# A change to a kernel

A Trainium2 kernel in raw Bass. Each change is traced through the code before it is run; then its result is given, and at the end why.

## The inputs

From the reference program:

~~~python
kernel_name = 'mk_seq_preln_d1_jaxref_r8_8495e8'
~~~

The reference program's inputs, by name, type and shape:

~~~text
L0_attn_x: float32 [4, 1024, 256]
L0_attn_z: float32 [4, 256, 256]
L0_attn_W_bc: float32 [128, 256]
L0_attn_W_dt: float32 [256, 64]
L0_attn_b_dt: float32 [256]
L0_attn_A_log: float32 [256, 32]
L0_attn_D_param: float32 [256]
L0_ffn_conv_w: float32 [256, 2]
L0_ffn_Wq: float32 [256, 128]
L0_ffn_Wk: float32 [256, 128]
L0_ffn_Wv: float32 [256, 256]
L0_ffn_Wg: float32 [256, 256]
L0_ffn_router_w: float32 [16, 16, 2]
L0_ffn_Wout: float32 [256, 256]
~~~

## The kernel

This version passes the check below. Parts that the changes do not touch are left out, as marked.

~~~python
import math
from contextlib import ExitStack
import concourse.bass as bass
from concourse import mybir
F32 = mybir.dt.float32
BF16 = mybir.dt.bfloat16
ALU = mybir.AluOpType
ACT = mybir.ActivationFunctionType
AX = mybir.AxisListType
B, L, D, N, R = 4, 1024, 256, 32, 64
P = 128
EPS = 1e-5
LT = L // P
TC = 32
TS = 16
CHUNKS = L // TC
SUBS = TC // TS
GROUPS = 4
GD = D // GROUPS
DQ, DG = 4, D // 4
UNIT_DG = 4
UNITS = DG // UNIT_DG
STEPS = SUBS * GROUPS
UNITS_PER_STEP = UNITS // STEPS
TERMS = 6
PARTS = 3
MOVING_PART = (0, 0, 0, 1, 1, 2)
COPIES = ((0, 3), (3, 2), (5, 1))
STATION_PART = (0, 1, 2, 0, 1, 0)
ROWS = DQ * TERMS * B
QROWS = TERMS * B
DU_COLS = TC // 4 * D
BANK = 512
H, HK, HV = 16, 8, 16
DK = H * HK
TURNS = 4
COL_V, COL_K = 0, D
COL_DIFF = COL_K + TURNS * DK
COL_Q = COL_DIFF + H
COL_G = COL_Q + DK
WCOLS = COL_G + D
ROPE_BASE = 10000.0
def sub(t, p0, n, off, *dims, pstep=1):
    a = t[p0:p0 + 1]
    return bass.AP(a.tensor, a.offset + off, [[a.ap[0][0] * pstep, n], *[list(d) for d in dims]])
def dram(t, off, *dims):
    return bass.AP(t.tensor, off, [list(d) for d in dims])
def build(nc, x, W_bc, W_dt, b_dt, A_log, D_param, conv_w, Wq, Wk, Wv, Wg, router_w, Wout, out):
    ctx = ExitStack()
    with ctx:
        def sb(name, shape, dt=F32):
            return ctx.enter_context(nc.sbuf_tensor(name, shape, dt))
        def sem(name):
            return ctx.enter_context(nc.semaphore(name))
        def scratch(name, shape, dt):
            return nc.dram_tensor(name, shape, dt).ap()
# ... lines 57 to 62 left out
        SLOT = 1024
        NSLOT = 24
        arena = sb("arena", [P, NSLOT * SLOT])
        def slot(i, n=1):
            return arena[:, i * SLOT:(i + n) * SLOT]
        CHUNK_ELEMS = D * TC
# ... lines 69 to 78 left out
        ident = sb("ident", [P, P])
# ... lines 80 to 82 left out
        psum = ctx.enter_context(nc.psum_tensor("psum", [P, 8 * BANK], F32))
        def bank(i, n=1):
            return psum[:, i * BANK:(i + n) * BANK]
        names = """own_made b_filled a_sta_zeroed c_sta_zeroed carried wv_sum wv_mean
            wv_centred weights_loaded ident_zeroed ident_ready zeros_ready wT_psum wT_ready a_exp a_neg a_hi
            a_res a_mid a_stored a_sta_loaded ones_ready stats_done var_done veps_ready rstd_ready xn_ready
            xnT_psum xnT_ready dT_psum dT_ready dtr_psum bc_psum dtr_ready c_ready dt_psum sp_abs sp_exp sp_ln delta_ready
            du_ready dhi_ready dres_ready dmid_ready dlo_ready uhi_ready ures_ready umid_ready ulo_ready
            bhi_ready bres_ready bmid_ready blo_ready xd_ready base_ready half_ready args_ready exp_done
            b_ready carry_ready decay_reset scan_done contract_done cpad_ready y_evac fw_loaded
            rd_ready wvT_psum wvT_ready wvd_psum wvd_ready tables_ready f_turned f_turn
            f_x1 f_stats f_aggr f_veps f_rstd f_shift
            f_xn f_xnT f_tap f_conv f_xcT f_proj_v f_proj_q f_proj_k0 f_proj_k1 f_proj_k23 f_proj_g f_q f_g f_df f_th
            f_qk_prod f_qkd f_ind f_eq f_cnt f_rcp f_sm f_wt f_cf f_av f_av_sum f_sq f_sumsq f_wt2 f_gvar f_seed
            f_square f_slope f_newton f_root f_factor f_gscaled f_gated f_gT_psum f_gT f_outp f_evac""".split()
        S = {n: sem(n) for n in names}
        x_loaded = [sem(f"x_loaded{k}") for k in range(2)]
        b_stored = [sem(f"b_stored{k}") for k in range(2)]
        base_stored = [sem(f"base_stored{k}") for k in range(2)]
        delta_stored = [sem(f"delta_stored{k}") for k in range(2)]
        du_stored = [sem(f"du_stored{k}") for k in range(2)]
        md_loaded = [sem(f"md_loaded{k}") for k in range(2)]
        mu_loaded = [sem(f"mu_loaded{k}") for k in range(2)]
        y_stored = [sem(f"y_stored{k}") for k in range(2)]
        f_loaded = [sem(f"f_loaded{k}") for k in range(2)]
        out_stored = [sem(f"out_stored{k}") for k in range(2)]
        x_t = [slot(0), slot(1)]
# ... lines 110 to 139 left out
        FY = 6
        fy = [slot(i) for i in range(FY)]
# ... lines 142 to 149 left out
        AV_TMP = (None, 13 * SLOT, 12 * SLOT + 512, 12 * SLOT + 256)
# ... lines 151 to 155 left out
        fout = [slot(21), slot(22)]
        def before(lt, k):
            return (lt - k) // 2
        def piped(eng, start, step, peeled=1, tail=2):
            start()
            for lt in range(2 * peeled):
                step(lt, lt % 2, lt, tail)
            with eng.Fori(peeled, (LT - tail) // 2) as it:
                for k in range(2):
                    step(2 * it + k, k, 2 * peeled, tail)
            for lt in range(LT - tail, LT):
                step(lt, lt % 2, 2 * peeled, LT - 1 - lt)
        def settle(eng):
            eng.wait_ge(S["weights_loaded"], 16 * 5)
        fw_t = delta_mov[0][:, :].bitcast(F32)
        fs_t = delta_mov[1][:, :].bitcast(F32)
        LH = B * H
        PAIR_OFF = (0, 4 * H, 7 * H, 9 * H)
        PAIRS_LH = 10 * H
        O_OUT = 2 * WCOLS
        O_WVT, O_CONV = O_OUT + 2 * D, O_OUT + 4 * D
        O_ROUTE, O_ROUTE_DIFF, O_RD = O_CONV + 4, O_CONV + 8, O_CONV + 12
        O_COS, O_SIN, O_HALF = O_RD + 32, O_RD + 48, O_RD + 64
        w_all = fw_t[:, 0:2 * WCOLS]
        w_out = fw_t[:, O_OUT:O_OUT + 2 * D]
# ... lines 181 to 188 left out
        O_IND, O_WT, O_EQ, O_CF, O_SUM, O_FACTOR, O_TURN = 192, 320, 448, 608, 768, 896, 2048
# ... lines 190 to 213 left out
        SCALE = HK ** -0.5
        NEWTON = 3
        FLOADS = 7
        def m_done(eng):
            for k in range(2):
                eng.wait_ge(y_stored[k], 16 * 4 * (CHUNKS // 2))
        def dims(t, off, *d):
            return sub(t, 0, P, off, *d)
        def load_f_weights(eng):
            ld = lambda dst, src: eng.dma_start(dst, src).then_inc(S["fw_loaded"], 16)
            wv = w_all.rearrange("p (h n) -> p h n", h=2)
            for w, o, n in ((Wq, COL_Q, DK), (Wk, COL_K + 3 * DK, DK), (Wv, COL_V, D), (Wg, COL_G, D)):
                ld(wv[:, :, o:o + n], w.rearrange("(h p) n -> p h n", p=P))
            ld(w_out.rearrange("p (h n) -> p h n", h=2), Wout.rearrange("(h p) n -> p h n", p=P))
            ld(conv.rearrange("p (h n) -> p h n", h=2), conv_w.rearrange("(h p) n -> p h n", p=P))
            ld(rt.rearrange("p (h n) -> p h n", h=2),
               dram(router_w, 0, (2, P), (2 * P, 2), (1, 2)))
        def f_load(eng, lt, k):
            for tile, source in ((fraw[k], y_d), (fbase[k], base_d)):
                eng.dma_start(tile.rearrange("p (b d) -> p b d", b=B),
                              dram(source, lt * (P * D), (D, P), (L * D, B), (1, D))).then_inc(f_loaded[k], 16)
        def phase_f_sync(eng):
            def load(lt):
                eng.wait_ge(S["f_x1"], lt - 1)
                f_load(eng, lt, lt % 2)
            load(2)
            m_done(eng)
            load(3)
            for lt in range(LT):
                if lt + 4 < LT:
                    load(lt + 4)
                eng.wait_ge(S["f_evac"], 2 * lt + 2)
                eng.dma_start(dram(out, lt * (P * D), (D, P), (L * D, B), (1, D)),
                              fout[lt % 2].rearrange("p (b d) -> p b d", b=B)).then_inc(out_stored[lt % 2], 16)
            for k in range(2):
                eng.wait_ge(out_stored[k], 16 * (LT // 2))
        def rope_table(pool, turn):
            for i in range(HK // 2):
                f = turn / ROPE_BASE ** (2 * i / HK)
                o = turn * (HK // 2) + i
                pool.memset(cos_t[:, o:o + 1], math.cos(f))
                ins = pool.memset(sin_t[:, o:o + 1], math.sin(f))
            ins.then_inc(S["tables_ready"], 1)
        def constants(pool):
            pool.memset(fhalf, -0.5)
            pool.memset(feq[:, PAIR_OFF[3]:PAIRS_LH], 1.0)
            pool.memset(fcnt[:, 3 * H:4 * H], 1.0).then_inc(S["tables_ready"], 1)
# ... lines 261 to 274 left out
        def turned_keys(pool, turn):
# ... lines 276 to 281 left out
                pool.wait_ge(S["tables_ready"], B + 1)
            for dst, table in ((turn_c, O_COS), (turn_s, O_SIN)):
                pool.tensor_tensor(dst.rearrange("p (a h i) -> p a h i", a=2, i=hk), keys,
                                   dims(fw_t, table + turn * hk, (0, 2), (0, 2 * H), (1, hk)), ALU.mult)\
                    .then_inc(S["f_turn"], 1)
            pool.wait_ge(S["f_turn"], 2 * turn)
            pool.tensor_tensor(mine(0), half(turn_c, 0), half(turn_s, 1), ALU.add)
            pool.tensor_tensor(mine(1), half(turn_c, 1), half(turn_s, 0), ALU.subtract).then_inc(S["f_turned"], 1)
        def phase_f_pool(pool):
            def x1(lt):
                pool.wait_ge(f_loaded[lt % 2], 32 * (lt // 2 + 1))
                if lt >= FY:
                    pool.wait_ge(S["f_outp"], lt - FY + 1)
                pool.tensor_tensor(fy[lt % FY], fraw[lt % 2], fbase[lt % 2], ALU.add).then_inc(S["f_x1"], 1)
            def rstds(lt):
                pool.wait_ge(S["f_veps"], lt + 1)
                if lt >= 2:
                    pool.wait_ge(S["f_xn"], lt - 1)
                pool.tensor_tensor(frstd[lt % 2], fveps, fhalf, ALU.pow).then_inc(S["f_rstd"], 1)
            def gates(lt):
                pool.wait_ge(S["f_factor"], lt + 1)
                pool.wait_ge(S["f_g"], 2 * lt + 2)
                g = fg[lt % 2].rearrange("p (c e) -> p c e", e=HV)
                pool.tensor_tensor(g, g, dims(fs_t, O_FACTOR, (1, LH), (0, HV)), ALU.mult).then_inc(S["f_gscaled"], 1)
            def values(lt):
                o = fo[lt % 2]
                for m in range(1, B):
                    pool.wait_ge(S["f_av"], B * lt + m + 1)
                    if m > 1:
                        pool.wait_ge(S["f_av_sum"], 3 * lt + m - 1)
                    n = (B - m) * D
                    pool.tensor_tensor(o[:, 0:n], o[:, 0:n], arena[:, AV_TMP[m]:AV_TMP[m] + n], ALU.add)\
                        .then_inc(S["f_av_sum"], 1)
            x1(0)
            x1(1)
            for i in range(-2, LT + 1):
                if i + 2 < LT:
                    rstds(i + 2)
                if 2 <= i + 3 < LT:
                    x1(i + 3)
                if 0 <= i - 1 < LT:
                    gates(i - 1)
                if 0 <= i < LT:
                    values(i)
        def routing_columns(pe):
            pe.wait_ge(S["fw_loaded"], 16 * FLOADS)
            pe.wait_ge(S["exp_done"], CHUNKS * UNITS)
            for a in range(2):
                for h in range(2):
                    tr = nc.tensor.transpose(bank(4)[:, (a * 2 + h) * P:(a * 2 + h + 1) * P],
                                             w_all[:, h * WCOLS + COL_V + a * P:h * WCOLS + COL_V + (a + 1) * P],
                                             ident[:, :])
            tr.then_inc(S["wvT_psum"], 1)
            pe.wait_ge(S["wvT_ready"], 1)
            pe.wait_ge(S["rd_ready"], 4)
            for h in range(2):
                for a in range(2):
                    mm = nc.tensor.matmul(bank(5)[:, h * H:(h + 1) * H], wvT[:, (a * 2 + h) * P:(a * 2 + h + 1) * P],
                                          rd[:, a * H:(a + 1) * H], start=(a == 0), stop=(a == 1))
            mm.then_inc(S["wvd_psum"], 1)
        K1_DF, K0_DF = 3 * DK, 3 * DK + H
        K3_DF, K2_AT = DK, DK + H
        def phase_f_pe(pe):
            def transposes(lt):
                pe.wait_ge(S["f_xn"], lt + 1)
                if lt:
                    pe.wait_ge(S["f_conv"], 2 * lt)
                    pe.wait_ge(S["f_tap"], 2 * lt)
                for h in range(2):
                    for b in range(B):
                        o = (h * B + b) * P
                        tr = nc.tensor.transpose(psum[:, o:o + P], fxn[:, b * D + h * P:b * D + (h + 1) * P],
                                                 ident[:, :])
                    tr.then_inc(S["f_xnT"], 1)
            def project(lt, b, at, col, n):
                for h in range(2):
                    xc = fxcT[lt % 2][:, (h * B + b) * P:(h * B + b + 1) * P]
                    mm = nc.tensor.matmul(psum[:, at:at + n], xc, w_all[:, h * WCOLS + col:h * WCOLS + col + n],
                                          start=(h == 0), stop=(h == 1))
                return mm
            def queries(lt):
                pe.wait_ge(S["f_xcT"], lt + 1)
                if lt == 0:
                    pe.wait_ge(S["wvd_ready"], 1)
                    pe.wait_ge(S["wv_centred"], 1)
                    pe.wait_ge(S["f_turned"], TURNS - 1)
                else:
                    pe.wait_ge(S["f_g"], 2 * lt - 1)
                for b in range(B):
                    mm = project(lt, b, 4 * BANK + (B - 1 - b) * DK, COL_Q, DK)
                mm.then_inc(S["f_proj_q"], 1)
            def keys_0(lt):
                if lt:
                    pe.wait_ge(S["f_g"], 2 * lt)
                project(lt, 0, 5 * BANK, COL_K, 4 * DK).then_inc(S["f_proj_k0"], 1)
            def keys_1(lt):
                pe.wait_ge(S["f_q"], lt + 1)
                project(lt, 1, 4 * BANK, COL_K + DK, 3 * DK + H)
                project(lt, 0, 4 * BANK + K0_DF, COL_DIFF, H).then_inc(S["f_proj_k1"], 1)
            def keys_23(lt):
                pe.wait_ge(S["f_qk_prod"], B * lt + 1)
                project(lt, 3, 5 * BANK, COL_K + 3 * DK, DK + H)
                project(lt, 2, 5 * BANK + K2_AT, COL_K + 2 * DK, 2 * DK + H).then_inc(S["f_proj_k23"], 1)
            def gates_01(lt):
                pe.wait_ge(S["f_qk_prod"], B * lt + 2)
                pe.wait_ge(S["f_df"], 2 * lt + 1)
                for b in (0, 1):
                    mm = project(lt, b, 4 * BANK + (1 - b) * D, COL_G, D)
                mm.then_inc(S["f_proj_g"], 1)
            def gates_23(lt):
                pe.wait_ge(S["f_qk_prod"], B * lt + 4)
                pe.wait_ge(S["f_df"], 2 * lt + 2)
                for b in (2, 3):
                    mm = project(lt, b, 5 * BANK + (3 - b) * D, COL_G, D)
                mm.then_inc(S["f_proj_g"], 1)
            def values(lt):
                if lt:
                    pe.wait_ge(S["f_av"], B * lt)
                for b in range(B):
                    mm = project(lt, b, 2 * BANK + b * D, COL_V, D)
                mm.then_inc(S["f_proj_v"], 1)
            def gate_transposes(lt):
                pe.wait_ge(S["f_gated"], lt + 1)
                if lt:
                    pe.wait_ge(S["f_evac"], 2 * lt)
                else:
                    pe.wait_ge(S["y_evac"], CHUNKS)
                for h in range(2):
                    for p in range(B):
                        o = 6 * BANK + (h * B + B - 1 - p) * P
                        tr = nc.tensor.transpose(psum[:, o:o + P], fgt[:, p * D + h * P:p * D + (h + 1) * P],
                                                 ident[:, :])
                    tr.then_inc(S["f_gT_psum"], 1)
            def output(lt):
                pe.wait_ge(S["f_gT"], 2 * lt + 2)
                for half in range(2):
                    nc.tensor.matmul(bank(6 + half), ident[:, :], fy[lt % FY][:, half * BANK:(half + 1) * BANK],
                                     start=True, stop=False, skip_group_check=True)
                for b in range(B):
                    for h in range(2):
                        mm = nc.tensor.matmul(psum[:, 6 * BANK + b * D:6 * BANK + (b + 1) * D],
                                              fgT[:, (h * B + b) * P:(h * B + b + 1) * P],
                                              w_out[:, h * D:(h + 1) * D], start=False, stop=(h == 1),
                                              skip_group_check=True)
                mm.then_inc(S["f_outp"], 1)
            for i in range(-1, LT + 2):
                main, ahead, done = 0 <= i < LT, i + 1 < LT, 0 <= i - 2
                if done:
                    gate_transposes(i - 2)
                if main:
                    keys_23(i)
                if ahead:
                    transposes(i + 1)
                if main:
                    gates_01(i)
                    gates_23(i)
# ... lines 438 to 444 left out
        def copy_routing_columns(act):
            act.wait_ge(S["wvT_psum"], 1)
            nc.scalar.copy(wvT, bank(4)).then_inc(S["wvT_ready"], 1)
            act.wait_ge(S["wvd_psum"], 1)
            nc.scalar.copy(dims(fw_t, COL_DIFF, (WCOLS, 2), (1, H)),
                           bank(5)[:, 0:2 * H].rearrange("p (a h) -> p a h", a=2)).then_inc(S["wvd_ready"], 1)
        def phase_f_act(act):
            def normalise(lt):
                act.wait_ge(S["f_shift"], lt + 1)
                if lt:
                    act.wait_ge(S["f_xnT"], 2 * lt)
                for b in range(B):
                    ins = nc.scalar.activation(fxn[:, b * D:(b + 1) * D], fy[lt % FY][:, b * D:(b + 1) * D],
                                               ACT.Identity, bias=fshift[lt % 2][:, b:b + 1],
                                               scale=frstd[lt % 2][:, b:b + 1])
                ins.then_inc(S["f_xn"], 1)
            def taps(lt):
                for h in range(2):
                    act.wait_ge(S["f_xnT"], 2 * lt + h + 1)
                    nc.scalar.activation(fxc[:, h * BANK:(h + 1) * BANK], bank(h), ACT.Copy,
                                         scale=conv[:, 2 * h + 1:2 * h + 2]).then_inc(S["f_tap"], 1)
            def conv_silu(lt):
                act.wait_ge(S["f_conv"], 2 * lt + 2)
                if lt >= 2:
                    act.wait_ge(S["f_proj_g"], 2 * (lt - 2) + 2)
                nc.scalar.activation(fxcT[lt % 2], fxc, ACT.Silu).then_inc(S["f_xcT"], 1)
            def query_silu(lt):
                act.wait_ge(S["f_proj_q"], lt + 1)
                if lt:
                    act.wait_ge(S["f_qk_prod"], B * lt)
                nc.scalar.activation(fq, bank(4), ACT.Silu).then_inc(S["f_q"], 1)
            def routing(lt):
                act.wait_ge(S["f_proj_k1"], lt + 1)
# ... lines 478 to 480 left out
                act.wait_ge(S["f_qk_prod"], B * lt + 2)
                nc.scalar.copy(fdf[:, 2 * H:4 * H], bank(4)[:, K1_DF:K1_DF + 2 * H]).then_inc(S["f_df"], 1)
                act.wait_ge(S["f_proj_k23"], lt + 1)
                nc.scalar.copy(fdf[:, 0:2 * H].rearrange("p (a h) -> p a h", a=2),
# ... lines 485 to 489 left out
                nc.scalar.activation(fabs, fabs, ACT.Tanh).then_inc(S["f_th"], 1)
            def gate_silu(lt, half):
                act.wait_ge(S["f_proj_g"], 2 * lt + half + 1)
                if lt >= 2 and half == 0:
                    act.wait_ge(S["f_gated"], lt - 1)
                nc.scalar.activation(fg[lt % 2][:, (1 - half) * BANK:(2 - half) * BANK], bank(4 + half), ACT.Silu)\
                    .then_inc(S["f_g"], 1)
            def squares(lt):
                act.wait_ge(S["f_av_sum"], 3 * lt + 3)
                if lt:
                    act.wait_ge(S["f_sumsq"], lt)
                nc.scalar.activation(fsq, fo[lt % 2], ACT.Square).then_inc(S["f_sq"], 1)
            def gT_copies(lt):
                for h in range(2):
                    act.wait_ge(S["f_gT_psum"], 2 * lt + h + 1)
                    if lt and h == 0:
                        act.wait_ge(S["f_outp"], lt)
                    nc.scalar.copy(fgT[:, h * BANK:(h + 1) * BANK], bank(6 + h)).then_inc(S["f_gT"], 1)
            def evacuate(lt):
                act.wait_ge(S["f_outp"], lt + 1)
                if lt >= 2:
                    act.wait_ge(out_stored[lt % 2], 16 * (lt // 2))
                for half in range(2):
                    nc.scalar.copy(fout[lt % 2][:, half * BANK:(half + 1) * BANK], bank(6 + half))\
                        .then_inc(S["f_evac"], 1)
            for i in range(-1, LT + 2):
                main, ahead, done = 0 <= i < LT, i + 1 < LT, 0 <= i - 2
                if ahead:
                    normalise(i + 1)
                if done:
                    gT_copies(i - 2)
                if main:
                    routing(i)
                if ahead:
                    taps(i + 1)
                if main:
                    gate_silu(i, 0)
                    gate_silu(i, 1)
                if ahead:
                    conv_silu(i + 1)
                if done:
                    evacuate(i - 2)
                if ahead:
                    query_silu(i + 1)
                if main:
                    squares(i)
        def phase_f_dve(dve):
            V = nc.vector
            def centre_v_columns():
                dve.wait_ge(S["fw_loaded"], 16 * FLOADS)
                dve.wait_ge(S["wvT_psum"], 1)
                wv_heads = dims(fw_t, COL_V, (WCOLS, 2), (HV, H), (1, HV))
                head_means = dims(fs_t, O_SUM, (H, 2), (1, H), (0, HV))
                V.tensor_reduce(fsum[0][:, 0:2 * H].rearrange("p (a h) -> p a h", a=2), wv_heads, AX.X, ALU.add)\
                    .then_inc(S["wv_sum"], 1)
                dve.wait_ge(S["wv_sum"], 1)
                V.tensor_scalar(fsum[0][:, 0:2 * H], fsum[0][:, 0:2 * H], 1.0 / HV, None, ALU.mult)\
                    .then_inc(S["wv_mean"], 1)
                dve.wait_ge(S["wv_mean"], 1)
                V.tensor_tensor(wv_heads, wv_heads, head_means, ALU.subtract).then_inc(S["wv_centred"], 1)
            def statistics(lt):
                dve.wait_ge(S["f_x1"], lt + 1)
                for b in range(B):
                    ins = V.bn_stats(fstats[:, 6 * b:6 * b + 6], fy[lt % FY][:, b * D:(b + 1) * D])
                ins.then_inc(S["f_stats"], 1)
                dve.wait_ge(S["f_stats"], lt + 1)
                nc.vector.memset(pacer[:, :], 0.0)
                for b in range(B):
                    ins = V.bn_aggr(fmv[:, 2 * b:2 * b + 2], fstats[:, 6 * b:6 * b + 6])
                ins.then_inc(S["f_aggr"], 1)
                dve.wait_ge(S["f_aggr"], lt + 1)
                V.tensor_scalar(fveps, fmv[:, 1:8:2], EPS, None, ALU.add).then_inc(S["f_veps"], 1)
            def shift(lt):
                dve.wait_ge(S["f_rstd"], lt + 1)
                V.scalar_tensor_tensor(out=fshift[lt % 2], in0=fmv[:, 0:7:2], scalar=-1.0, in1=frstd[lt % 2],
                                       op0=ALU.mult, op1=ALU.mult).then_inc(S["f_shift"], 1)
            def conv_tap(lt, h):
                dve.wait_ge(S["f_tap"], 2 * lt + h + 1)
                later = fxc[:, h * BANK + P:(h + 1) * BANK]
                V.scalar_tensor_tensor(out=later, in0=bank(h)[:, 0:3 * P], scalar=conv[:, 2 * h:2 * h + 1],
                                       in1=later, op0=ALU.mult, op1=ALU.add).then_inc(S["f_conv"], 1)
            K_AT = (5 * BANK, 4 * BANK, 5 * BANK + K2_AT, 5 * BANK)
            def qk_product(lt, m):
                if m == 0:
                    dve.wait_ge(S["f_q"], lt + 1)
                dve.wait_ge(S[("f_proj_k0", "f_proj_k1", "f_proj_k23", "f_proj_k23")[m]], lt + 1)
                if m == 2:
                    dve.wait_ge(S["f_df"], 2 * lt + 2)
                n, o = (B - m) * DK, PAIR_OFF[m] * HK
                V.tensor_tensor(fprod[:, o:o + n], fq[:, 0:n], psum[:, K_AT[m]:K_AT[m] + n], ALU.mult)\
                    .then_inc(S["f_qk_prod"], 1)
            def qk_sums(lt):
                dve.wait_ge(S["f_qk_prod"], B * lt + B)
                V.tensor_reduce(fqkd, fprod.rearrange("p (c e) -> p c e", e=HK), AX.X, ALU.add)\
                    .then_inc(S["f_qkd"], 1)
            def indicator(lt):
                dve.wait_ge(S["f_df"], 2 * lt + 2)
                V.tensor_scalar(find, fdf, 0.0, None, ALU.is_gt).then_inc(S["f_ind"], 1)
            def same_choice(lt, m):
                dve.wait_ge(S["f_ind"], lt + 1)
                n, o = B - m, PAIR_OFF[m]
                V.tensor_tensor(feq[:, o:o + n * H].rearrange("p (l h) -> p l h", h=H),
                                find[:, 0:n * H].rearrange("p (l h) -> p l h", h=H),
                                dims(fs_t, O_IND + (B - 1 - m) * H, (0, n), (1, H)), ALU.is_equal)\
                    .then_inc(S["f_eq"], 1)
            def count(lt, m):
                n, o = (B - m) * H, PAIR_OFF[m]
                dve.wait_ge(S["f_eq"], 3 * lt + min(m + 1, 3))
                if m > 1:
                    dve.wait_ge(S["f_cnt"], 3 * lt + m - 1)
                V.tensor_tensor(fcnt[:, 0:n], feq[:, 0:n] if m == 1 else fcnt[:, 0:n], feq[:, o:o + n], ALU.add)\
                    .then_inc(S["f_cnt"], 1)
            def best_score(lt):
                dve.wait_ge(S["f_th"], 2 * lt + 2)
                V.tensor_scalar(fsm, fabs, 0.5 * SCALE, 0.5 * SCALE, ALU.mult, ALU.add).then_inc(S["f_sm"], 1)
            def one_over_count(lt):
                dve.wait_ge(S["f_cnt"], 3 * lt + 3)
                V.reciprocal(frcp, fcnt).then_inc(S["f_rcp"], 1)
            def weight(lt):
                dve.wait_ge(S["f_rcp"], lt + 1)
                dve.wait_ge(S["f_sm"], lt + 1)
                V.tensor_tensor(fwt[lt % 2], fsm, frcp, ALU.mult).then_inc(S["f_wt"], 1)
            def coefficients(lt):
                dve.wait_ge(S["f_qkd"], lt + 1)
                dve.wait_ge(S["f_eq"], 3 * lt + 3)
                V.tensor_tensor(fcf, feq, fqkd, ALU.mult).then_inc(S["f_cf"], 1)
            def av_product(lt, m):
                if m == 0:
                    dve.wait_ge(S["f_cf"], lt + 1)
                    dve.wait_ge(S["f_proj_v"], lt + 1)
                    if lt:
                        dve.wait_ge(S["f_av_sum"], 3 * lt)
                n = B - m
                dst = arena[:, AV_TMP[m]:AV_TMP[m] + n * D] if m else fo[lt % 2]
                V.tensor_tensor(dst.rearrange("p (l h e) -> p l h e", l=n, e=HV),
                                dims(fs_t, O_CF + PAIR_OFF[m], (H, n), (1, H), (0, HV)),
                                dims(psum, 2 * BANK + m * D, (0, n), (HV, H), (1, HV)), ALU.mult)\
                    .then_inc(S["f_av"], 1)
            def sums_of_squares(lt):
                dve.wait_ge(S["f_sq"], lt + 1)
                V.tensor_reduce(fsum[lt % 2], fsq.rearrange("p (c e) -> p c e", e=HV), AX.X, ALU.add)\
                    .then_inc(S["f_sumsq"], 1)
            def weight_squared(lt):
                dve.wait_ge(S["f_wt"], lt + 1)
                V.scalar_tensor_tensor(out=fwt2, in0=fwt[lt % 2], scalar=1.0 / HV, in1=fwt[lt % 2],
                                       op0=ALU.mult, op1=ALU.mult).then_inc(S["f_wt2"], 1)
            def variance(lt):
                dve.wait_ge(S["f_wt2"], lt + 1)
                dve.wait_ge(S["f_sumsq"], lt + 1)
                V.tensor_tensor(fgv, fsum[lt % 2], fwt2, ALU.mult).then_inc(S["f_gvar"], 1)
            def variance_eps(lt):
                dve.wait_ge(S["f_gvar"], 2 * lt + 1)
                V.tensor_scalar(fgv, fgv, EPS, None, ALU.add).then_inc(S["f_gvar"], 1)
            v_bits, y_bits = fgv.bitcast(mybir.dt.int32), fgr.bitcast(mybir.dt.int32)
            def seed_shift(lt):
                dve.wait_ge(S["f_gvar"], 2 * lt + 2)
                V.tensor_scalar(y_bits, v_bits, 1, None, ALU.logical_shift_right).then_inc(S["f_seed"], 1)
            def seed(lt):
                dve.wait_ge(S["f_seed"], 2 * lt + 1)
                V.tensor_scalar(y_bits, y_bits, -1.0, float(0x5F3759DF), ALU.mult, ALU.add).then_inc(S["f_seed"], 1)
            def newton_square(lt, n):
                if n == 0:
                    dve.wait_ge(S["f_seed"], 2 * lt + 2)
                else:
                    dve.wait_ge(S["f_newton"], (NEWTON - 1) * lt + n)
                V.tensor_tensor(fnt, fgr, fgr, ALU.mult).then_inc(S["f_square"], 1)
            def newton_slope(lt, n):
                dve.wait_ge(S["f_square"], NEWTON * lt + n + 1)
                V.scalar_tensor_tensor(out=fnt, in0=fnt, scalar=-0.5, in1=fgv, op0=ALU.mult, op1=ALU.mult)\
                    .then_inc(S["f_slope"], 1)
            def newton_step(lt, n):
                dve.wait_ge(S["f_slope"], NEWTON * lt + n + 1)
                V.scalar_tensor_tensor(out=fgr, in0=fnt, scalar=1.5, in1=fgr, op0=ALU.add, op1=ALU.mult)\
                    .then_inc(S["f_newton"], 1)
            def weighted_root(lt):
                V.tensor_tensor(fyw, fgr, fwt[lt % 2], ALU.mult).then_inc(S["f_root"], 1)
            def factor(lt):
                dve.wait_ge(S["f_slope"], NEWTON * lt + NEWTON)
                dve.wait_ge(S["f_root"], lt + 1)
                if lt:
                    dve.wait_ge(S["f_gscaled"], lt)
                V.scalar_tensor_tensor(out=ffactor, in0=fnt, scalar=1.5, in1=fyw, op0=ALU.add, op1=ALU.mult)\
                    .then_inc(S["f_factor"], 1)
            def gated(lt):
                dve.wait_ge(S["f_gscaled"], lt + 1)
                if lt:
                    dve.wait_ge(S["f_gT_psum"], 2 * lt)
                V.tensor_tensor(fgt, fo[lt % 2], fg[lt % 2], ALU.mult).then_inc(S["f_gated"], 1)
            dve.wait_ge(S["tables_ready"], B + 1)
            for i in range(-2, LT + 1):
                main, last = 0 <= i < LT, 0 <= i - 1
                stats, conv_next = i + 2 < LT, 0 <= i + 1 < LT
                if main:
                    qk_product(i, 0)
                    qk_product(i, 1)
                if stats:
                    statistics(i + 2)
                if i == -2:
                    shift(0)
                    centre_v_columns()
                if last:
# ... lines 691 to 742 left out
                    newton_square(i - 1, 2)
                    weighted_root(i - 1)
                    newton_slope(i - 1, 2)
                if main:
                    av_product(i, 0)
                if last:
                    factor(i - 1)
                if main:
                    for m in range(1, B):
                        av_product(i, m)
                if last:
                    gated(i - 1)
        block = ctx.enter_context(nc.Block())
        def tiles(eng, count, body):
            body(0, True, False)
            with eng.Fori(1, count - 1) as it:
                body(it, False, False)
            body(count - 1, False, True)
        dp_view = lambda h: dparts[h].rearrange("p (s n) -> p s n", s=3)
        up_view = lambda h: uparts[h].rearrange("p (s n) -> p s n", s=3)
        bp_view = lambda h: bparts[h].rearrange("p (s n) -> p s n", s=3)
        PAIRS = LT // 2
        MD_LOADS = DQ * PARTS
        MU_LOADS = 4 + SUBS
        def p_done(eng):
            for k in range(2):
                eng.wait_ge(b_stored[k], 16 * TERMS * PAIRS)
                eng.wait_ge(delta_stored[k], 16 * 2 * PARTS * PAIRS)
                eng.wait_ge(du_stored[k], 16 * TERMS * PAIRS)
                eng.wait_ge(base_stored[k], 16 * PAIRS)
        @block.sync
        def _(sp_):
            def load_x(lt, k):
                sp_.dma_start(x_t[k].rearrange("p (b d) -> p b d", b=B),
                              dram(x, lt * (P * D), (D, P), (L * D, B), (1, D))).then_inc(x_loaded[k], 16)
# ... lines 778 to 784 left out
            sp_.dma_start(bdt_row.rearrange("p (q d) -> p q d", q=DQ), dram(b_dt, 0, (0, 1), (1, DQ), (DQ, DG)),
                          allow_slow_non_contiguous=True).then_inc(S["weights_loaded"], 16)
            load_x(1, 1)
            sp_.wait_ge(S["zeros_ready"], 1)
# ... lines 789 to 797 left out
            def load_a_sta(q):
                sp_.wait_ge(S["a_stored"], 16 * TERMS)
                sp_.wait_ge(S["a_sta_zeroed"], 1)
                for b in range(B):
                    sp_.dma_start(sub(a_sta, q * QROWS + b, TERMS, b * N, (P, DG), (1, N), pstep=B),
                                  dram(a_terms_d, q * N, (D * N, TERMS), (DQ * N, DG), (1, N)))\
                       .then_inc(S["a_sta_loaded"], 16)
            def store_terms(scratch_d, per_term, part, offset, dims_, order, count):
                for s, which in enumerate(order):
                    sp_.dma_start(dram(scratch_d, s * per_term + offset, *dims_), part(which)).then_inc(count, 16)
            def store_base(lt, k):
                settle(sp_)
                sp_.wait_ge(S["base_ready"], lt + 1)
                sp_.dma_start(dram(base_d, lt * (P * D), (D, P), (L * D, B), (1, D)),
                              base[k].rearrange("p (b d) -> p b d", b=B)).then_inc(base_stored[k], 16)
            def store_b(lt, k):
                settle(sp_)
                sp_.wait_ge(S["blo_ready"], lt + 1)
                store_terms(b_terms_d, B * L * P, lambda p: bp_view(k)[:, p].rearrange("p (b n) -> p b n", b=B),
                            lt * (P * P), ((P, P), (L * P + N, B), (1, N)), STATION_PART, b_stored[k])
            def load_md(c, k):
                for q in range(DQ):
                    for part, (row, copies) in enumerate(COPIES):
                        sp_.dma_start(sub(delta_mov[k], q * QROWS + row * B, copies * B, q * TC * DG, (1, TC * DG)),
                                      dram(delta_terms_d, part * (B * L * D) + q * DG * TC + c * (B * TC * D),
                                           (0, copies), (TC * D, B), (1, TC * DG))).then_inc(md_loaded[k], 16)
            def load_mu(c, k):
                for j in range(4):
                    sp_.dma_start(sub(du_mov[k], j * QROWS, QROWS, j * DU_COLS, (4 * D, SUBS), (1, 4 * D)),
                                  dram(du_terms_d, j * 4 * D + c * (TC * D), (L * D, QROWS), (TS * D, SUBS),
                                       (1, 4 * D))).then_inc(mu_loaded[k], 16)
                for s in range(SUBS):
                    sp_.dma_start(sub(b_sta[k], 0, ROWS, s * 4 * P, (1, 4 * P)),
                                  dram(b_terms_d, s * TS * P + c * (TC * P), (4 * P, 4), (L * P, QROWS),
                                       (1, 4 * P))).then_inc(mu_loaded[k], 16)
# ... lines 833 to 860 left out
            def start():
                store_base(0, 0)
                load_x(2, 0)
                sp_.wait_ge(S["b_filled"], 16 * 6)
                store_b(0, 0)
            piped(sp_, start, step, 1, 4)
            def store_y(c, k):
                settle(sp_)
                sp_.wait_ge(S["y_evac"], c + 1)
                for j in range(4):
                    sp_.dma_start(dram(y_d, c * (TC * D) + j * D, (4 * D, TC // 4), (L * D, B), (1, D)),
                                  y_rows[k][32 * j:32 * j + 32, :]).then_inc(y_stored[k], 16)
# ... lines 873 to 898 left out
        def _(pool):
            pool.memset(ident[:, :], 0.0).then_inc(S["ident_zeroed"], 1)
            pool.wait_ge(S["ident_zeroed"], 1)
            pool.affine_select(out=ident[:, :], in_=ident[:, :], compare_op=ALU.not_equal, fill=1.0,
# ... lines 903 to 916 left out
            def rstds(lt, k):
                pool.wait_ge(S["veps_ready"], lt + 1)
                pool.tensor_tensor(rstd[:, 4 * k:4 * k + 4], veps[:, 4 * k:4 * k + 4], half_neg, ALU.pow)\
                    .then_inc(S["rstd_ready"], 1)
            def bases(lt, k, seen):
                pool.wait_ge(S["xn_ready"], lt + 1)
                if seen == 2:
                    pool.wait_ge(base_stored[k], 16 * before(lt, k))
                pool.tensor_tensor(base[k].rearrange("p (b d) -> p b d", b=B),
                                   xn[k].rearrange("p (b d) -> p b d", b=B),
                                   d_bc.unsqueeze(1).to_broadcast([P, B, D]), ALU.mult)\
                    .then_inc(S["xd_ready"], 1)
                pool.wait_ge(S["xd_ready"], lt + 1)
                pool.tensor_tensor(base[k], base[k], x_t[k], ALU.add).then_inc(S["base_ready"], 1)
            def start():
                rstds(0, 0)
                rstds(1, 1)
                bases(0, 0, 0)
# ... lines 935 to 952 left out
            pool.wait_ge(S["c_sta_zeroed"], 2)
            pool.wait_ge(S["c_ready"], LT)
            pool.wait_ge(S["own_made"], 3)
            def m_pair(it, first, last):
                for k in range(2):
# ... lines 958 to 966 left out
                    for s in range(SUBS):
                        for g in range(GROUPS):
                            G = c * STEPS + s * GROUPS + g
# ... lines 970 to 1000 left out
        def _(pe):
# ... lines 1002 to 1010 left out
            def delta_transposes(lt, k, started):
                pe.wait_ge(S["delta_ready"], lt + 1)
                for h in range(2):
                    if started or h == 1:
                        pe.wait_ge(S["dT_ready"], 2 * lt + h)
                    for b in range(B):
                        tr = nc.tensor.transpose(sub(psum, 0, P, 7 * BANK + b * TC, (B * TC, P // TC), (1, TC)),
                                                 delta[k][:, b * D + h * P:b * D + (h + 1) * P], ident[:, :])
                    tr.then_inc(S["dT_psum"], 1)
# ... lines 1020 to 1067 left out
            pe.wait_ge(S["a_sta_loaded"], 16 * DQ * B)
            pe.wait_ge(S["delta_ready"], LT)
            def decay_args(c, k, u, started):
                if started:
                    pe.wait_ge(S["exp_done"], c * UNITS + u - 1)
                for i in range(UNIT_DG):
                    dg = u * UNIT_DG + i
                    mm = nc.tensor.matmul(
                        psum[:, (4 + u % 2) * BANK + i * P:(4 + u % 2) * BANK + (i + 1) * P],
                        a_sta[0:ROWS, dg * P:(dg + 1) * P],
                        sub(delta_mov[k], 0, ROWS, dg * TC, (TC * DG, DQ), (1, TC)), start=True, stop=True)
                mm.then_inc(S["args_ready"], 1)
                return mm
            def contract(c, k, s, quads):
                for qq in quads:
                    for j in range(4):
                        t = s * TS + 4 * qq + j
                        q = t // 4
                        mm = nc.tensor.matmul(
                            psum[32 * j:32 * j + 32, (6 + k) * BANK:(6 + k) * BANK + D],
                            c_sta[k][:, t * 32:(t + 1) * 32],
                            sub(arena, 0, P, (2 * CHUNK_ELEMS + s * D * TS) + 4 * qq + j, (TS, D)),
                            start=(q == 0), stop=(q == TC // 4 - 1), skip_group_check=True)
                return mm
            pe.wait_ge(md_loaded[0], 16 * MD_LOADS)
            for u in range(UNITS):
                mm = decay_args(0, 0, u, u >= 2)
            pe.wait_ge(S["c_ready"], LT)
            pe.wait_ge(S["blo_ready"], LT)
            def m_pair(it, first, last):
                for k in range(2):
# ... lines 1099 to 1102 left out
                    for s in range(SUBS):
                        for g in range(GROUPS):
                            step = s * GROUPS + g
                            G = c * STEPS + step
# ... lines 1107 to 1139 left out
        def _(act):
            act.wait_ge(S["wT_psum"], 1)
            nc.scalar.copy(w_bcT, bank(6)[:, 0:256]).then_inc(S["wT_ready"], 1)
            nc.scalar.copy(w_dtT.rearrange("p (q d) -> p q d", q=DQ),
                           sub(psum, 0, R, 6 * BANK + 256, (1, DQ), (DQ, DG))).then_inc(S["wT_ready"], 1)
            nc.scalar.activation(a_neg, a_log_n, ACT.Exp).then_inc(S["a_exp"], 1)
            def xnTs(lt, k, seen):
                for h in range(2):
                    act.wait_ge(S["xnT_psum"], 2 * lt + h + 1)
                    if seen == 2 and h == 0:
                        act.wait_ge(S["bc_psum"], lt - 1)
                    nc.scalar.copy(xnT[k][:, h * BANK:(h + 1) * BANK], bank(h)).then_inc(S["xnT_ready"], 1)
            def projections(lt, k, seen):
                act.wait_ge(S["dtr_psum"], lt + 1)
                if seen == 2:
                    act.wait_ge(S["dt_psum"], lt - 1)
                nc.scalar.copy(dtr[k][0:R, :], bank(2)[0:R, :]).then_inc(S["dtr_ready"], 1)
                act.wait_ge(S["bc_psum"], lt + 1)
                nc.scalar.copy(c_all[:, bass.ds(lt * P, P)], bank(3)[:, 0:P]).then_inc(S["c_ready"], 1)
            def start():
                xnTs(0, 0, 0)
                act.wait_ge(S["ones_ready"], 1)
                projections(0, 0, 0)
            def step(lt, k, seen, more):
                act.wait_ge(S["dt_psum"], lt + 1)
                if seen:
                    act.wait_ge(S["delta_ready"], lt)
                nc.scalar.activation(sp, bank(4, 2), ACT.Abs).then_inc(S["sp_abs"], 1)
                act.wait_ge(S["sp_abs"], lt + 1)
                nc.scalar.activation(sp, sp, ACT.Exp, scale=-1.0).then_inc(S["sp_exp"], 1)
# ... lines 1170 to 1177 left out
                for h in range(2):
                    act.wait_ge(S["dT_psum"], 2 * lt + h + 1)
                    nc.scalar.copy(deltaT[k][:, h * BANK:(h + 1) * BANK], bank(7)).then_inc(S["dT_ready"], 1)
                act.wait_ge(S["dT_ready"], 2 * lt + 2)
                if seen == 2:
                    act.wait_ge(delta_stored[k], 16 * 2 * PARTS * before(lt, k))
                nc.scalar.copy(dp_view(k)[:, 0], deltaT[k]).then_inc(S["dhi_ready"], 1)
                act.wait_ge(S["dres_ready"], lt + 1)
                nc.scalar.copy(dp_view(k)[:, 1], dres).then_inc(S["dmid_ready"], 1)
            piped(act, start, step)
            act.wait_ge(S["du_ready"], LT)
            act.wait_ge(S["base_ready"], LT)
            def exps(c, k, u):
                act.wait_ge(S["args_ready"], c * UNITS + u + 1)
                nc.scalar.activation(
                    sub(arena, 0, P, k * CHUNK_ELEMS + u * 16 * TS, (TS, 16), (D * TS, SUBS), (1, TS)),
                    sub(psum, 0, P, (4 + u % 2) * BANK, (TC, 16), (TS, SUBS), (1, TS)), ACT.Exp)\
                    .then_inc(S["exp_done"], 1)
            for u in range(UNITS):
                exps(0, 0, u)
            act.wait_ge(S["dlo_ready"], LT)
            act.wait_ge(S["ulo_ready"], LT)
            for k in range(2):
                act.wait_ge(base_stored[k], 16 * PAIRS)
# ... lines 1202 to 1225 left out
            act.wait_ge(y_stored[1], 64 * (CHUNKS // 2 - 1))
            nc.scalar.copy(y_rows[1][:, :], bank(7)[:, 0:D]).then_inc(S["y_evac"], 1)
            phase_f_act(act)
        @block.vector
        def _(dve):
            def zero(t):
                nc.vector.memset(t[:, :].bitcast(F32), 0.0).then_inc(S["zeros_ready"], 1)
            zero(delta_mov[0])
            ZERO_AT = {3: du_mov[0], 2: delta_mov[1], 1: du_mov[1]}
            def statistics(lt, k):
# ... lines 1236 to 1247 left out
                nc.vector.tensor_scalar(veps[:, 4 * k:4 * k + 4], mv[:, 8 * k + 1:8 * k + 8:2], EPS, None,
                                        ALU.add).then_inc(S["veps_ready"], 1)
            def normalise(lt, k, seen):
                xv = x_t[k].rearrange("p (b d) -> p b d", b=B)
                dve.wait_ge(S["rstd_ready"], lt + 1)
                if seen == 2:
                    dve.wait_ge(S["xnT_psum"], 2 * lt - 2)
                    dve.wait_ge(S["xd_ready"], lt - 1)
                for b in range(B):
                    ins = nc.vector.tensor_scalar(xn[k][:, b * D:(b + 1) * D], xv[:, b, :],
                                                  mv[:, 8 * k + 2 * b:8 * k + 2 * b + 1],
                                                  rstd[:, 4 * k + b:4 * k + b + 1], ALU.subtract, ALU.mult)
                ins.then_inc(S["xn_ready"], 1)
# ... lines 1261 to 1274 left out
            def split_a():
                pv = a_parts.rearrange("p (s n) -> p s n", s=3)
                dve.wait_ge(S["a_exp"], 1)
                nc.vector.tensor_scalar(a_neg, a_neg, -1.0, None, ALU.mult).then_inc(S["a_neg"], 1)
                dve.wait_ge(S["a_neg"], 1)
                nc.vector.tensor_copy(pv[:, 0], a_neg).then_inc(S["a_hi"], 1)
                dve.wait_ge(S["a_hi"], 1)
                nc.vector.tensor_tensor(a_res, a_neg, pv[:, 0], ALU.subtract).then_inc(S["a_res"], 1)
                dve.wait_ge(S["a_res"], 1)
                nc.vector.tensor_copy(pv[:, 1], a_res).then_inc(S["a_mid"], 1)
                dve.wait_ge(S["a_mid"], 1)
                nc.vector.tensor_tensor(pv[:, 2], a_res, pv[:, 1], ALU.subtract).then_inc(S["a_mid"], 1)
            def start():
                statistics(0, 0)
                split_a()
                normalise(0, 0, 0)
                statistics(1, 1)
                normalise(1, 1, 0)
                b_split(0, 0, 0)
            def step(lt, k, seen, more):
# ... lines 1295 to 1299 left out
                nc.vector.scalar_tensor_tensor(out=delta[k], in0=bank(4, 2), scalar=0.0, in1=sp,
                                               op0=ALU.max, op1=ALU.add).then_inc(S["delta_ready"], 1)
                dve.wait_ge(S["delta_ready"], lt + 1)
                nc.vector.tensor_tensor(du[k].rearrange("p (b d q) -> p b d q", b=B, q=DQ),
# ... lines 1304 to 1329 left out
            def m_pair(it, first, last):
                for k in range(2):
                    c = 2 * it + k
                    for s in range(SUBS):
                        if first and k == 0 and s == 1:
                            p_done(dve)
                        for g in range(GROUPS):
                            step = s * GROUPS + g
                            G = c * STEPS + step
# ... lines 1339 to 1353 left out
_INS = ["L0_attn_x", "L0_attn_W_bc", "L0_attn_W_dt", "L0_attn_b_dt", "L0_attn_A_log", "L0_attn_D_param",
        "L0_ffn_conv_w", "L0_ffn_Wq", "L0_ffn_Wk", "L0_ffn_Wv", "L0_ffn_Wg", "L0_ffn_router_w", "L0_ffn_Wout"]
def kernel(**inputs):
# ... lines 1357 to 1361 left out
    for name in _INS:
        a = _np.ascontiguousarray(inputs[name])
        arrays[f"in_{name}"] = a
        args.append(nc.dram_tensor(f"in_{name}", a.shape, F32, kind="ExternalInput").ap())
    out = nc.dram_tensor("out_0", (B, L, D), F32, kind="ExternalOutput").ap()
# ... lines 1367 to 1370 left out
~~~

## The check

Each version is built for the chip and then run in the instruction-level simulator with its race detector on. The run must end, and the outputs must be finite and agree with the reference within bounds. A version can fail by a data race, a semaphore race, a deadlock, NaN or inf, wrong values, a read of memory that it has not written, or a refusal by the build. The simulator fills memory that was never written with NaN and refuses most reads of bytes that still belong to an earlier tile.

## Change 1, to the kernel above

~~~diff
--- before.py
+++ after.py
@@ -94,7 +94,7 @@
             f_x1 f_stats f_aggr f_veps f_rstd f_shift
             f_xn f_xnT f_tap f_conv f_xcT f_proj_v f_proj_q f_proj_k0 f_proj_k1 f_proj_k23 f_proj_g f_q f_g f_df f_th
             f_qk_prod f_qkd f_ind f_eq f_cnt f_rcp f_sm f_wt f_cf f_av f_av_sum f_sq f_sumsq f_wt2 f_gvar f_seed
-            f_square f_slope f_newton f_root f_factor f_gscaled f_gated f_gT_psum f_gT f_outp f_evac""".split()
+            f_square f_slope f_newton f_root f_factor f_gscaled f_gated f_gT_psum f_gT f_outp f_evac f_out""".split()
         S = {n: sem(n) for n in names}
         x_loaded = [sem(f"x_loaded{k}") for k in range(2)]
         b_stored = [sem(f"b_stored{k}") for k in range(2)]
@@ -238,11 +238,10 @@
                 f_load(eng, lt, lt % 2)
             load(2)
             m_done(eng)
-            load(3)
+            for lt in range(3, LT):
+                load(lt)
             for lt in range(LT):
-                if lt + 4 < LT:
-                    load(lt + 4)
-                eng.wait_ge(S["f_evac"], 2 * lt + 2)
+                eng.wait_ge(S["f_out"], lt + 1)
                 eng.dma_start(dram(out, lt * (P * D), (D, P), (L * D, B), (1, D)),
                               fout[lt % 2].rearrange("p (b d) -> p b d", b=B)).then_inc(out_stored[lt % 2], 16)
             for k in range(2):
@@ -291,7 +290,7 @@
             def x1(lt):
                 pool.wait_ge(f_loaded[lt % 2], 32 * (lt // 2 + 1))
                 if lt >= FY:
-                    pool.wait_ge(S["f_outp"], lt - FY + 1)
+                    pool.wait_ge(S["f_out"], lt - FY + 1)
                 pool.tensor_tensor(fy[lt % FY], fraw[lt % 2], fbase[lt % 2], ALU.add).then_inc(S["f_x1"], 1)
             def rstds(lt):
                 pool.wait_ge(S["f_veps"], lt + 1)
@@ -312,6 +311,9 @@
                     n = (B - m) * D
                     pool.tensor_tensor(o[:, 0:n], o[:, 0:n], arena[:, AV_TMP[m]:AV_TMP[m] + n], ALU.add)\
                         .then_inc(S["f_av_sum"], 1)
+            def residual(lt):
+                pool.wait_ge(S["f_evac"], lt + 1)
+                pool.tensor_tensor(fout[lt % 2], fout[lt % 2], fy[lt % FY], ALU.add).then_inc(S["f_out"], 1)
             x1(0)
             x1(1)
             for i in range(-2, LT + 1):
@@ -323,6 +325,8 @@
                     gates(i - 1)
                 if 0 <= i < LT:
                     values(i)
+                if 0 <= i - 2:
+                    residual(i - 2)
         def routing_columns(pe):
             pe.wait_ge(S["fw_loaded"], 16 * FLOADS)
             pe.wait_ge(S["exp_done"], CHUNKS * UNITS)
@@ -403,7 +407,7 @@
             def gate_transposes(lt):
                 pe.wait_ge(S["f_gated"], lt + 1)
                 if lt:
-                    pe.wait_ge(S["f_evac"], 2 * lt)
+                    pe.wait_ge(S["f_evac"], lt)
                 else:
                     pe.wait_ge(S["y_evac"], CHUNKS)
                 for h in range(2):
@@ -414,15 +418,11 @@
                     tr.then_inc(S["f_gT_psum"], 1)
             def output(lt):
                 pe.wait_ge(S["f_gT"], 2 * lt + 2)
-                for half in range(2):
-                    nc.tensor.matmul(bank(6 + half), ident[:, :], fy[lt % FY][:, half * BANK:(half + 1) * BANK],
-                                     start=True, stop=False, skip_group_check=True)
                 for b in range(B):
                     for h in range(2):
                         mm = nc.tensor.matmul(psum[:, 6 * BANK + b * D:6 * BANK + (b + 1) * D],
                                               fgT[:, (h * B + b) * P:(h * B + b + 1) * P],
-                                              w_out[:, h * D:(h + 1) * D], start=False, stop=(h == 1),
-                                              skip_group_check=True)
+                                              w_out[:, h * D:(h + 1) * D], start=(h == 0), stop=(h == 1))
                 mm.then_inc(S["f_outp"], 1)
             for i in range(-1, LT + 2):
                 main, ahead, done = 0 <= i < LT, i + 1 < LT, 0 <= i - 2
@@ -509,9 +509,7 @@
                 act.wait_ge(S["f_outp"], lt + 1)
                 if lt >= 2:
                     act.wait_ge(out_stored[lt % 2], 16 * (lt // 2))
-                for half in range(2):
-                    nc.scalar.copy(fout[lt % 2][:, half * BANK:(half + 1) * BANK], bank(6 + half))\
-                        .then_inc(S["f_evac"], 1)
+                nc.scalar.copy(fout[lt % 2], bank(6, 2)).then_inc(S["f_evac"], 1)
             for i in range(-1, LT + 2):
                 main, ahead, done = 0 <= i < LT, i + 1 < LT, 0 <= i - 2
                 if ahead:
@@ -527,7 +525,7 @@
                     gate_silu(i, 1)
                 if ahead:
                     conv_silu(i + 1)
-                if done:
+                if done and i - 2 < LT - 1:
                     evacuate(i - 2)
                 if ahead:
                     query_silu(i + 1)
@@ -675,6 +673,11 @@
                 if lt:
                     dve.wait_ge(S["f_gT_psum"], 2 * lt)
                 V.tensor_tensor(fgt, fo[lt % 2], fg[lt % 2], ALU.mult).then_inc(S["f_gated"], 1)
+            def last_residual():
+                lt = LT - 1
+                dve.wait_ge(S["f_outp"], lt + 1)
+                dve.wait_ge(out_stored[lt % 2], 16 * (lt // 2))
+                V.tensor_tensor(fout[lt % 2], fy[lt % FY], bank(6, 2), ALU.add).then_inc(S["f_out"], 1)
             dve.wait_ge(S["tables_ready"], B + 1)
             for i in range(-2, LT + 1):
                 main, last = 0 <= i < LT, 0 <= i - 1
@@ -752,6 +755,7 @@
                         av_product(i, m)
                 if last:
                     gated(i - 1)
+            last_residual()
         block = ctx.enter_context(nc.Block())
         def tiles(eng, count, body):
             body(0, True, False)
~~~

### Trace

1. Hunks in order.
   - `names`: new semaphore `f_out`.
   - `phase_f_sync`: `load(3..7)` all precede the stores. The store waits on `f_out >= lt + 1` instead of `f_evac >= 2*lt + 2`.
   - `x1`: reuse of an `fy` slot waits on `f_out` instead of `f_outp`.
   - Pool `residual(lt)`: in place `fout += fy`, increments `f_out`; called for `i - 2 >= 0`.
   - `gate_transposes`: waits on `f_evac >= lt`.
   - `output`: the identity matmuls are gone; groups now start at `h == 0`.
   - `evacuate`: one copy over `bank(6, 2)`, one increment, skipped for lt = 7.
   - DVE `last_residual`: adds `fy[1]` and banks 6-7 into `fout[1]`, increments `f_out`.

2. `f_evac` counts. LT = 8, and evacuate runs for lt 0..6, so the total is 7. `gate_transposes(7)` waits on 7, met by evacuate(6), and `gate_transposes(1)` waits on 1. `residual(lt)` waits on `lt + 1`, so 1..7. All are reachable and all increments come from ACT. The counts agree.

3. Do the early loads block the sync queue? `load(7)` waits on `f_x1 >= 6`, which means x1(0)..x1(5). None of those takes the `lt >= FY` branch (FY = 6), so no store is needed first. Pool emits x1(5) at i = 2, before `residual(0)` in that trip. ACT's evacuate(2) waits on `out_stored[0] >= 16`, which is store(0), issued after `load(7)` and after `f_out >= 1`. Each load reuses `fraw[k]` and `fbase[k]` only after x1(lt-2): `wait_ge(S["f_x1"], lt - 1)`.

4. Can pool order deadlock? The middle trip i = 3 runs rstds(5), x1(6), gates(2), values(3), residual(1). x1(6) needs `f_out >= 1`, set by residual(0) at i = 2. residual(1) needs evacuate(1), at ACT i = 3. That copy follows normalise(4), gT_copies(1), routing(3), taps(4), the gate silus and conv_silu(4). normalise(4) needs f_rstd 5, from rstds(4) at Pool i = 2, before residual(0). The gates and values DVE needs in i = 3 precede residual(1) on Pool. DVE's statistics(5) needs x1(5), also Pool i = 2. The middle of DVE's trip and the tail of PE's are left out. In the printed lines no cycle appears.

5. The end of the loops. Pool stops at i = 8, where it runs gates(7) and then residual(6), so it gives seven `f_out` increments. DVE gives the eighth after its loop. PE and ACT run to i = 9, where `gate_transposes(7)` and `output(7)` raise `f_outp` to 8. `last_residual` also waits on `out_stored[1] >= 48`, met by stores 1, 3 and 5. The total of 8 satisfies the final store, so nothing hangs here.

6. PSUM groups in `output`. Each b has two matmuls over 256 columns, the first with `start=True`. Two b's share a 2 KiB bank, but b = 0 closes before b = 1 starts. The Trainium skill's PSUM page says the flag clears bits over the bank, not data, so the finished sum stays. Within one group nothing else clears the bits. The sums stay right.

7. Operand legality. `nc.scalar.copy(fout, bank(6, 2))` reads 1024 fp32 over two banks, which ScalarE may read. Pool's `residual` touches only SBUF, as it must. `last_residual` has one PSUM input and one SBUF input, within VectorE's rule of one PSUM tensor input. No refusal appears.

8. Who still reads what? `fout[k]` is written by ACT, then by Pool after `f_evac`, then stored after `f_out`; evacuate(lt+2) waits on `out_stored`. `fy[0]` is rewritten by x1(6) after `f_out >= 1`, so residual(0) has read it. normalise(0) and statistics(0) are upstream of evacuate(0). `fy[1]` for lt = 7 was written by x1(7), and DVE's own statistics(7) waited on `f_x1 >= 8`. Banks 6-7 at the end: ACT's gT copies finished before `output(7)` through `f_gT`, and evacuate(7) is skipped. These accesses are ordered.

9. Now `f_out` has two producers: Pool for counts 1..7 and DVE for the eighth. Is DVE's increment ordered after Pool's residual(6)?
   - `residual(6)` waits on `f_evac >= 7`.
   - `last_residual` waits on `f_outp >= 8` and `out_stored[1] >= 48`.
   - `f_outp` 8 follows output(7), gT_copies(7) and gate_transposes(7). That last one waits on `f_gated >= 8` and `f_evac >= 7`.
   - `f_gated` 8 needs `f_gscaled` 8, from gates(7), which sits before residual(6) in Pool's queue.
   - `out_stored[1] >= 48` needs store(5), hence `f_out >= 6`, hence residual(5).

   So both increments hang off evacuate(6) and neither waits on the other. Nothing in `last_residual` waits for `f_out >= 7`.

10. What does that do to the waits? Sync waits on `f_out >= 7` before store(6) from `fout[0]`. With six Pool increments in, either residual(6) or the DVE add can make it 7. If DVE came first, store(6) would read `fout[0]` without its residual while Pool writes it. In likely timing Pool wins: residual(6) starts once evacuate(6) lands, while the DVE path first needs eight transposes, two ACT copies and sixteen matmuls. That is timing, not an order: no semaphore carries residual(6) to DVE or to that wait. A different increment can meet the wait at 7.

11. Could another edge order it? Pool has no later instruction that DVE, PE or ACT waits on after residual(6): gates(7) precedes it and values stops at lt = 7 in trip i = 7. Sync's store(6) itself increments `out_stored[0]`, which `last_residual` (lt = 7, index 1) does not read. No edge exists.

12. Weighing. Counts, slots, PSUM groups and operands hold, and no deadlock shows in the printed lines. The fault is the shared `f_out`: a wait at 7 that Pool's or DVE's increment can meet, unordered on every schedule. The possible overlap on `fout[0]` is its consequence, and values would likely be right in the probable timing. The forecast is that the race detector reports the semaphore first.

Verdict before the run: it fails with a semaphore race (chance of passing: 7 in 100).

### Result

The version failed with a semaphore race.

~~~text
SemaphoreRace: DVE (I-6033) increments semaphore 222:f_out from 7 to 8 and is not ordered after SP (I-736)'s wait for it >= 7, which can be met by Pool (I-1427) (incremented it to 7) and also by this update: on hardware the wait may pass after either.
~~~

## Trying a fix

Steps 9 and 10 found this: I-6033 is the DVE add in `last_residual`, I-1427 is Pool's `residual(6)`, and I-736 is the sync wait before store 6. DVE has to wait for the 7 increments of `f_out` that Pool makes before adding its own.

~~~diff
--- before.py
+++ after.py
@@ -678,4 +678,5 @@
                 dve.wait_ge(S["f_outp"], lt + 1)
                 dve.wait_ge(out_stored[lt % 2], 16 * (lt // 2))
+                dve.wait_ge(S["f_out"], lt)
                 V.tensor_tensor(fout[lt % 2], fy[lt % FY], bank(6, 2), ALU.add).then_inc(S["f_out"], 1)
             dve.wait_ge(S["tables_ready"], B + 1)
~~~

With `lt` equal to 7, DVE's increment comes after all seven of Pool's, the ones that the sync wait at 7 counts, so it can no longer stand in for one. The new wait closes no printed cycle: `residual(6)` needs evacuate(6) and gates(7), whose DVE inputs precede `last_residual`. The totals stay 7 and 8. What remains is a fault in left-out lines, such as a user of the halved `f_evac` counts, which seems unlikely. Chance of passing: 91 in 100.

The patched version passed the check.

The run confirms that the wait for 7 removes the race and deadlocks nothing in the simulator; the patched version was not run on a chip. The patch cures the fault and keeps the whole change. It gives up the freedom of DVE's last add to run beside `residual(6)`, whose data it does not need. A separate semaphore for the last store would keep that freedom. No left-out user of `f_evac` stopped the run.

## Why change 1 failed

The message gives the rule: an increment that could also meet another engine's wait is refused when it is not ordered after that wait. It is equally safe when ordered after the increments that the wait counted. Before the change, the store waited on `f_evac`, which ACT alone incremented, so no second producer could meet its wait.

The output on a chip could be wrong: were DVE first, sync could store `fout[0]` before Pool has finished adding into it. That order was not run, and Pool likely wins in ordinary timing.

The trace in hindsight. The forecast was right, by the right cause. Step 9 decided it: it traced both increments back to evacuate(6) and found that nothing in `last_residual` waits for `f_out >= 7`. Step 11 then looked for another edge and found none.

Step 8's "These accesses are ordered" is too broad: the store of `fout[0]` for lt = 6 is not ordered after `residual(6)`, as step 10 itself goes on to find. Step 10 is false in "sixteen matmuls": `output` now runs four b by two h, which is eight. Its timing argument is softened by that, but its conclusion that timing is no order stands.

Step 4 rested partly on left-out lines of DVE and PE; the patched version, which has the same loops, ran without deadlock in the simulator.

To carry over. When a change lets a second engine increment a counting semaphore, check that each wait which is not meant to count that engine's increment can be met only by the intended increments, by finding an edge that orders the second engine's increment after that wait, or after the increments that the wait counts. An order that holds only by likely timing does not count.
